# A change to a kernel

A Trainium2 kernel in Tile. Each change is traced through the code before it is run; then its result is given, and at the end why.

## The inputs

From the reference program:

~~~python
kernel_name = 'mk_xattn_ffn_d2_seqx_r4_f62e88'
~~~

The reference program's inputs, by name, type and shape:

~~~text
x: float32 [4, 1024, 256]
ctx_768: float32 [4, 64, 192]
mask_BxS2_bk0: bool [4, 64]
L0_xattn_W_q: float32 [256, 512]
L0_xattn_W_k: float32 [192, 512]
L0_xattn_W_v: float32 [192, 512]
L0_xattn_W_o: float32 [512, 256]
L0_xattn_b_o: float32 [256]
L0_ffn_Wr: float32 [256, 8]
L0_ffn_W1: float32 [8, 256, 1024]
L0_ffn_W2: float32 [8, 1024, 256]
L1_xattn_w_q: float32 [256, 1024]
L1_xattn_w_k: float32 [192, 1024]
L1_xattn_w_v: float32 [192, 1024]
L1_xattn_w_o: float32 [1024, 256]
L1_xattn_b_o: float32 [256]
L1_ffn_Wg: float32 [256, 8]
L1_ffn_W11: float32 [8, 256, 512]
L1_ffn_W12: float32 [8, 256, 512]
L1_ffn_W2: float32 [8, 512, 256]
~~~

## The kernel

This version passes the check below. Parts that the changes do not touch are left out, as marked.

~~~python
from contextlib import nullcontext
import concourse.bass as bass
import concourse.tile as tile
from concourse import mybir
from concourse.bass import ds
from concourse.masks import make_identity
F32 = mybir.dt.float32
F16 = mybir.dt.float16
BF16 = mybir.dt.bfloat16
I32 = mybir.dt.int32
U8 = mybir.dt.uint8
AF = mybir.ActivationFunctionType
ALU = mybir.AluOpType
AX = mybir.AxisListType
PSUM = bass.MemoryType.PSUM
DRAM = bass.MemoryType.DRAM
T = 4096
D = 256
NT = T // 128
E = 8
CAP = 640
HA = 384
MAXT = (2 * T + E * 127) // 128
G = 4
DX = D + 2
DV = D + E
XS = 640 // 128 + 1
RG = 8
WAVES = (2 * RG - E + 1, 2 * RG, 2 * RG, MAXT - 6 * RG + E - 1)
EPS = 1e-5
S_X = 2.0 ** 11
S_R = 2.0 ** 8
S_M = 2.0 ** 10
S_P = 2.0 ** 12
S_V = 2.0 ** 8
S_L = S_P * S_V
S_WR = S_L / S_R
S_A = 2.0 ** 10
# ... lines 39 to 43 left out
NEG = -(2.0 ** 100)
TM = {}
def tm(name, default):
    return TM.get(name, default)
class Net:
    def __init__(self, tc, a, out):
        self.tc, self.nc, self.a, self.out = tc, tc.nc, a, out
    def at(self, t, fn, *args):
        self.ev.append((t, len(self.ev), fn, args))
    def core(self, t, fn, *args):
        def go():
            with self.tc.issue_after(self.tail) if self.tail else nullcontext():
                self.tail = fn(*args).ins
        go.__name__ = fn.__name__
        self.at(t, go)
    def emit(self):
        ev, self.ev = self.ev, []
        for _, _, fn, args in sorted(ev, key=lambda x: x[:2]):
            fn(*args)
    def split(self, hi, lo, src, scale):
        nc = self.nc
        nc.scalar.activation(hi, src, AF.Copy, scale=scale)
        nc.vector.scalar_tensor_tensor(lo, src, scale, hi, ALU.mult, ALU.subtract)
    def mm3(self, out, pairs, first=True, last=True):
        nc = self.nc
        n = len(pairs)
        for i, (ah, al, bh, bl) in enumerate(pairs):
            nc.tensor.matmul(out, ah, bh, start=first and i == 0, stop=False)
            nc.tensor.matmul(out, ah, bl, start=False, stop=False)
            r = nc.tensor.matmul(out, al, bh, start=False, stop=last and i == n - 1)
        return r
    def pmm(self):
        return self.ps.tile([128, 512], F32, name="mm", tag="mm", bufs=3)
    def ptr(self):
        return self.ps.tile([128, 512], F32, name="tr", tag="tr", bufs=3)
    def pacc(self):
        return self.ps.tile([128, DV], F32, name="acc", tag="acc", bufs=2)
    def pair_rows(self, t, i):
        return t[i * 128:(i + 2) * 128, :].rearrange("(k p) d -> p k d", p=128)
    def consts(self, cp):
        nc = self.nc
        t = lambda shape, dt, name: cp.tile(shape, dt, name=name)
# ... lines 86 to 128 left out
    def ctx_setup(self, cp, st):
        nc = self.nc
        cx = st.tile([128, 2, 192], F32, name="cx")
        nc.sync.dma_start(cx, self.a["ctx_768"].rearrange("b k c -> (b k) c").rearrange("(r p) c -> p r c", p=128))
        self.cTh = cp.tile([96, 2, 256], F16, name="cTh")
        self.cTl = cp.tile([96, 2, 256], F16, name="cTl")
# ... lines 135 to 141 left out
    def router_setup(self, cp, st, w, name):
        nc = self.nc
        f = st.tile([128, 2, E], F32, name="wr" + name)
# ... lines 145 to 148 left out
        wr = cp.tile([128, 2, E], F32, name="wrc" + name)
        nc.vector.tensor_tensor(wr, f, ps[:, None, 0:E].to_broadcast([128, 2, E]), ALU.subtract)
        h = cp.tile([128, 2, E], F16, name="wrh" + name)
        l = cp.tile([128, 2, E], F16, name="wrl" + name)
        self.split(h, l, wr, S_WR)
        return wr, h, l
    def block_diagonal(self, st):
        self.bd = {}
        for n in ("kh", "kl", "vh", "vl"):
            t = self.bd[n] = st.tile([128, 4, 4, 2, 64], F16, name="bd" + n)
            self.nc.vector.memset(t[0:64, :, :, 1, :], 0.0)
            self.nc.vector.memset(t[64:128, :, :, 0, :], 0.0)
    def attn_setup(self, st, t0, dt, Mh, Ml, Vh, Vl, wq, wk, wv, wo, bo, wr, H, first=False):
        nc = self.nc
        kv, bd, s = {}, self.bd, {}
        def load():
            for n, w, shape in (("k", wk, [96, 2, 512]), ("q", wq, [128, 2, 512]), ("v", wv, [96, 2, 512]),
                                ("o", wo, [128, 4, 256])):
                f = s["f" + n] = st.tile(shape, F32, name="w" + n, tag="wf", bufs=4)
                nc.sync.dma_start(f, w.rearrange("(c p) n -> p c n", p=shape[0]))
            s["b"] = st.tile([1, DV], F32, name="bo", tag="bo")
            nc.sync.dma_start(s["b"][:, 0:D], bo[None, :])
            s["bc"] = st.tile([128, 2], F32, name="boc", tag="boc")
            nc.sync.dma_start(s["bc"], bo.rearrange("(c p) -> p c", p=128))
        def convert(n):
            for x in "hl":
                s[n + x] = st.tile([96, 2, 512], F16, name="w" + n + x, tag="w" + n + x)
            for c in range(2):
                self.split(s[n + "h"][:, c, :], s[n + "l"][:, c, :], s["f" + n][:, c, :], S_A)
        def convert_o():
            for x in "hl":
                s["o" + x] = st.tile([128, 4, DV], F16, name="wo" + x, tag="wo" + x)
                s["b" + x] = st.tile([1, DV], F16, name="bo" + x, tag="bo" + x)
            for j in (0, 2):
                self.split(s["oh"][:, j:j + 2, 0:D], s["ol"][:, j:j + 2, 0:D], s["fo"][:, j:j + 2, :], S_A)
        def woT(jj):
            if jj == 0:
                s["oT"] = st.tile([128, 4, 2, 128], F32, name="woT", tag="woT")
            ps = self.ptr()
            for j in range(2):
                for c in range(2):
                    nc.tensor.transpose(ps[:, j * 256 + c * 128:j * 256 + c * 128 + 128],
                                        s["fo"][:, 2 * jj + j, c * 128:(c + 1) * 128], self.ident)
            nc.scalar.copy(s["oT"][:, 2 * jj:2 * jj + 2].rearrange("p j c n -> p (j c n)"), ps)
        def wor():
            ps = self.pacc()
            for j in range(4):
                for c in range(2):
                    nc.tensor.matmul(ps[:, j * E:(j + 1) * E], s["oT"][:, j, c, :], wr()[:, c, :],
                                     start=c == 0, stop=c == 1)
            for c in range(2):
                nc.tensor.matmul(ps[0:1, 4 * E:5 * E], s["bc"][:, c:c + 1], wr()[:, c, :], start=c == 0, stop=c == 1)
            self.split(s["oh"][:, :, D:], s["ol"][:, :, D:], ps[:, 0:4 * E].rearrange("p (j e) -> p j e", j=4), S_A)
            nc.vector.tensor_copy(s["b"][:, D:], ps[0:1, 4 * E:5 * E])
            self.split(s["bh"], s["bl"], s["b"], S_V * S_A / 64.0 / H)
        def wqT(jj):
            if jj == 0:
                for x in "hl":
                    s["q" + x] = st.tile([128, 4, 256], F16, name="wq" + x, tag="wq" + x)
            if True:
# ... lines 209 to 214 left out
                mq = st.tile([128, 2], F32, name="mq", tag="mq", bufs=2)
                nc.vector.tensor_reduce(mq, v, AX.X, ALU.add)
                qc = st.tile([128, 2, 256], F32, name="qc", tag="qc")
# ... lines 218 to 237 left out
        def m(j, c, b0):
            ps = self.pmm()
            cs = slice(c * 128, (c + 1) * 128)
            js = slice(j * 128, (j + 1) * 128)
            self.mm3(ps[:, b0 * 128:], [(s["qh"][:, j, cs], s["ql"][:, j, cs], f(bd["kh"][:, j, b0:]), f(bd["kl"][:, j, b0:]))])
            self.split(Mh[:, b0:, c, js], Ml[:, b0:, c, js], ps[:, b0 * 128:].rearrange("p (b n) -> p b n", n=128), sm)
        def m0(c):
            ps = self.pmm()
            cs = slice(c * 128, (c + 1) * 128)
            for j in range(4):
                self.mm3(ps[:, j * 128:(j + 1) * 128],
                         [(s["qh"][:, j, cs], s["ql"][:, j, cs], f(bd["kh"][:, j, 0:1]), f(bd["kl"][:, j, 0:1]))])
            self.split(Mh[:, 0, c, :], Ml[:, 0, c, :], ps, sm)
        def vo_mm(o, j, b, cs):
            f = lambda t: t[:, j, b].rearrange("p h k -> p (h k)")
            self.mm3(o, [(f(bd["vh"]), f(bd["vl"]), s["oh"][:, j, cs], s["ol"][:, j, cs])], last=False)
            nc.tensor.matmul(o, self.row64, s["bh"][:, cs], start=False, stop=False)
            nc.tensor.matmul(o, self.row64, s["bl"][:, cs], start=False, stop=True)
        def vr(j):
            ps = self.pacc()
            for b in range(4):
                vo_mm(ps[:, b * E:(b + 1) * E], j, b, slice(D, DV))
            self.split(Vh[:, :, j, D:], Vl[:, :, j, D:], ps[:, 0:4 * E].rearrange("p (b e) -> p b e", b=4), 1.0 / S_A)
        def vo(b, jj):
            ps = self.pmm()
            for j in range(2):
                vo_mm(ps[:, j * 256:(j + 1) * 256], 2 * jj + j, b, slice(0, D))
            js = slice(2 * jj, 2 * jj + 2)
            self.split(Vh[:, b, js, 0:D], Vl[:, b, js, 0:D], ps.rearrange("p (j n) -> p j n", j=2), 1.0 / S_A)
        at = lambda t, fn, *args: self.at(t0 + t * dt, fn, *args)
# ... lines 268 to 292 left out
    def stats(self, t, xs, mv, then=None):
        nc, s = self.nc, {}
        def stat():
            s["st"] = self.sp.tile([128, 2, 6], F32, name="lnst", tag="lnst", bufs=3)
            for k, x in enumerate(xs()):
                nc.vector.bn_stats(s["st"][:, k, :], x)
        def aggr():
            for k, m in enumerate(mv()):
                nc.vector.bn_aggr(m, s["st"][:, k, :])
            if then:
                then()
        self.at(t, stat)
        self.at(t + 0.4, aggr)
    def var_pair(self, t, xs, var):
        nc = self.nc
        def one(k):
            j = self.sp.tile([128, D], BF16, name="junk", tag="junk", bufs=1)
            nm = self.sp.tile([128, 1], F32, name="lnnm", tag="lnnm", bufs=2)
            nc.scalar.activation(j, xs()[k], AF.Copy, scale=-(D ** -1.5), accum_out=nm)
            nc.scalar.activation(j, xs()[k], AF.Square, scale=D ** -0.5, bias=nm, accum_out=var()[:, k:k + 1])
        self.at(t, one, 0)
        self.at(t + 0.5, one, 1)
    def rstd(self, out, var, scale):
        nc = self.nc
        nc.gpsimd.tensor_scalar(out, var, EPS, scale ** -2, ALU.add, ALU.mult)
        nc.gpsimd.tensor_tensor(out, out, self.mhalf[:, 0:out.shape[-1]], ALU.pow)
    def xT_pair(self, t, xn, out):
        nc, s = self.nc, {}
        def tr():
            s["ps"] = self.ptr()
            v = s["ps"].rearrange("p (c t n) -> p c t n", c=2, t=2)
            for k, x in enumerate(xn()):
                for c in range(2):
                    r = nc.tensor.transpose(v[:, c, k, :], x[:, c * 128:(c + 1) * 128], self.ident)
            return r
        f = lambda t: t.rearrange("p c t n -> p (c t n)")
        def hi():
            s["h"] = self.sp.tile([128, 2, 2, 128], F16, name="xTh", tag="xTh", bufs=4)
            nc.scalar.activation(f(s["h"]), s["ps"], AF.Copy, scale=S_R)
        def lo():
            l = self.sp.tile([128, 2, 2, 128], F16, name="xTl", tag="xTl", bufs=4)
            nc.vector.scalar_tensor_tensor(f(l), s["ps"], S_R, f(s["h"]), ALU.mult, ALU.subtract)
            out(s["h"], l)
# ... lines 336 to 338 left out
    def attn_unit(self, a, t, x, rs, m, bias, acc, first, last, wr=None, lg=None, res=None, cb=None):
        nc, s = self.nc, {}
        flat = lambda t: t.rearrange("p h k -> p (h k)")
        def sim():
            s["sim"] = self.pmm()
            (xh, xl), (Mh, Ml, _, _) = x(), m()
            r = self.mm3(s["sim"], [(xh[:, c, :], xl[:, c, :], Mh[:, c, :], Ml[:, c, :]) for c in range(2)],
                         last=bias is None)
            if bias is not None:
                r = nc.tensor.matmul(s["sim"], self.onesb, bias(), start=False, stop=True)
            return r
        def mx():
            s["e"] = self.sp.tile([128, 8, 64], F32, name="e", tag="e", bufs=self.nbuf)
            nc.scalar.copy(flat(s["e"]), s["sim"])
            s["mx"] = self.sp.tile([128, 8], F32, name="mx", tag="mx", bufs=4)
            nc.vector.tensor_reduce(s["mx"], s["sim"].rearrange("p (h k) -> p h k", h=8), AX.X, ALU.max)
        def sub():
            nc.gpsimd.tensor_tensor(s["e"], s["e"], s["mx"][:, :, None].to_broadcast([128, 8, 64]), ALU.subtract)
        def exp():
            nc.scalar.activation(s["e"], s["e"], AF.Exp, scale=rs())
        def add():
            s["sm"] = self.sp.tile([128, 8], F32, name="sme", tag="sme", bufs=4)
            nc.vector.tensor_reduce(s["sm"], s["e"], AX.X, ALU.add)
            nc.vector.reciprocal(s["sm"], s["sm"])
        def mul():
            nc.gpsimd.tensor_tensor(s["e"], s["e"], s["sm"][:, :, None].to_broadcast([128, 8, 64]), ALU.mult)
        def tr():
            ef = flat(s["e"])
            s["pt"] = self.ptr()
            for j in range(4):
                r = nc.tensor.transpose(s["pt"][:, j * 128:(j + 1) * 128], ef[:, j * 128:(j + 1) * 128], self.ident)
            return r
        def hi():
            s["ph"] = self.sp.tile([128, 512], F16, name="ph", tag="ph", bufs=self.nbuf - 1)
            nc.scalar.activation(s["ph"], s["pt"], AF.Copy, scale=S_P)
        def lo():
            s["pl"] = self.sp.tile([128, 512], F16, name="pl", tag="pl", bufs=self.nbuf - 1)
            nc.vector.scalar_tensor_tensor(s["pl"], s["pt"], S_P, s["ph"], ALU.mult, ALU.subtract)
        def out():
            _, _, Vh, Vl = m()
            js = lambda j: slice(j * 128, (j + 1) * 128)
            mm = [(acc(), s["ph"][:, js(j)], s["pl"][:, js(j)], Vh[:, j, :], Vl[:, j, :]) for j in range(4)]
            if last:
                (xh, xl), (wh, wl) = x(), wr()
                mm[1:1] = [(acc()[:, D:], xh[:, c, :], xl[:, c, :], wh[:, c, :], wl[:, c, :]) for c in range(2)]
            for i, (o, ah, al, bh, bl) in enumerate(mm):
                r = self.mm3(o, [(ah, al, bh, bl)], first=first and i == 0, last=last and i == len(mm) - 1)
            return r
        def evac():
            s["y"] = self.sp.tile([128, D], F32, name="ao", tag="ao", bufs=2)
            if cb:
                nc.scalar.activation(s["y"], acc()[:, 0:D], AF.Identity, scale=1.0 / S_L, bias=cb())
            else:
                nc.scalar.activation(s["y"], acc()[:, 0:D], AF.Copy, scale=1.0 / S_L)
            nc.vector.tensor_copy(lg(), acc()[:, D:])
        def resid():
            nc.gpsimd.tensor_tensor(res(), s["y"], res(), ALU.add)
        for n, dt, fn in (("sim", 0.0, sim), ("mx", 1.5, mx), ("sub", 2.3, sub), ("exp", 3.5, exp), ("add", 4.2, add),
                          ("mul", 5.2, mul), ("tr", 8.9, tr), ("hi", 9.5, hi), ("lo", 10.1, lo), ("out", 13.1, out)):
            (self.core if n in ("sim", "tr", "out") else self.at)(t + tm(a + n, dt), fn)
        if last:
            self.at(t + tm(a + "evac", 14.6), evac)
            self.at(t + tm(a + "resid", 15.0), resid)
    def spread(self, t, dt, gen):
        gen = gen()
        done = [False]
        def step():
            if not done[0]:
                try:
                    next(gen)
                except StopIteration:
                    done[0] = True
        for k in range(70):
            self.at(t + k * dt, step)
        def finish():
            for _ in gen:
                pass
        self.at(t + 70 * dt, finish)
    def first_max(self, r, L, tag, oh=None):
        nc, rp = self.nc, self.rp
        B = [128, RG, E]
        mx = rp.tile([128, RG], F32, name="lmx" + tag, tag="lmx" + tag)
        nc.vector.tensor_reduce(mx, L, AX.X, ALU.max)
        yield
        eq = rp.tile(B, F32, name="eq", tag="eq")
# ... lines 424 to 433 left out
    def prefix(self, oh, carry):
        nc = self.nc
        cnt = self.pacc()[:, 0:RG * E].rearrange("p (t e) -> p t e", e=E)
        nc.tensor.matmul(cnt, self.triu, oh, start=True, stop=False)
        nc.tensor.matmul(cnt, self.ones, carry[:, None, :].to_broadcast([128, RG, E]), start=False, stop=False)
        for k in range(RG - 1):
            n = RG - 1 - k
            nc.tensor.matmul(cnt[:, k + 1:, :], self.ones, oh[:, k:k + 1, :].to_broadcast([128, n, E]),
                             start=False, stop=k == RG - 2)
        return cnt
    def count(self, oh, carry):
        nc = self.nc
        s = self.rp.tile([128, E], F32, name="cs", tag="cs")
        nc.vector.tensor_reduce(s, oh.rearrange("p t e -> p e t"), AX.X, ALU.add)
        nc.vector.tensor_tensor(carry, carry, s, ALU.add)
    def l0_attention(self, t0, P):
        nc, a = self.nc, self.a
        S = [dict() for _ in range(NT)]
        grp, lg = {}, {}
        xs = lambda i: grp[i // G][:, i % G, 0:D]
        mvx = lambda i: grp[i // G][:, i % G, D:DX]
        def load(g):
            grp[g] = self.sp.tile([128, G, DX], F32, name="xg", tag="xg", bufs=5)
            nc.sync.dma_start(grp[g][:, :, 0:D],
                              a["x"][g * G * 128:(g + 1) * G * 128, :].rearrange("(k p) d -> p k d", p=128))
        def var(i):
            if "v" not in S[i]:
                S[i]["v"] = self.sp.tile([128, 2], F32, name="lnv", tag="lnv", bufs=1)
            return S[i]["v"]
        def rs(i):
            r = self.sp.tile([128, 2], F32, name="lnrs", tag="lnrs", bufs=3)
            self.rstd(r, S[i]["v"], 1.0 / (S_R * S_M))
            for k in range(2):
                S[i + k]["rs"] = r[:, k:k + 1]
        def put(i, h, l):
            for k in range(2):
                S[i + k]["xT"] = (h[:, :, k, :], l[:, :, k, :])
        def acc(i):
            if "acc" not in S[i]:
                S[i]["acc"] = self.pacc()
            return S[i]["acc"]
        def store(i):
            nc.sync.dma_start(self.pair_rows(self.X1, i), grp[i // G][:, i % G:i % G + 2, :])
            nc.gpsimd.tensor_copy(self.mv1[:, i:i + 2, :], grp[i // G][:, i % G:i % G + 2, D:DX])
        def lgr(r):
            if r not in lg:
                lg[r] = self.rp.tile([128, RG, E], F32, name="lg", tag="lg", bufs=2)
            return lg[r]
# ... lines 482 to 501 left out
    def l0_route(self, lg, r):
        nc, rp = self.nc, self.rp
        B = [128, RG, E]
        R = dict(rv=rp.tile([128, RG], F32, name="rv", tag="rv"), oh=rp.tile(B, F16, name="oh", tag="oh"))
# ... lines 506 to 509 left out
        t3 = rp.tile(B, F32, name="t3", tag="t3")
        nc.vector.tensor_tensor(t3, cnt, oh, ALU.mult)
        yield
        pos = rp.tile([128, RG], F32, name="pos", tag="pos")
# ... lines 514 to 517 left out
        ge = rp.tile(B5, F32, name="ge5", tag="ge5")
        nc.vector.tensor_tensor(ge, pos[:, :, None].to_broadcast(B5), self.thr, ALU.is_gt)
        yield
        ch = rp.tile([128, RG], F32, name="ch", tag="ch")
        nc.vector.tensor_reduce(ch, ge, AX.X, ALU.add)
        yield
        lf = rp.tile([128, RG], F32, name="lf", tag="lf")
        nc.vector.scalar_tensor_tensor(lf, ch, -128.0, pos, ALU.mult, ALU.add)
        hf = rp.tile([128, RG], F32, name="hf", tag="hf")
# ... lines 527 to 536 left out
        t = lambda n: rp.tile([128, RG], F32, name=n, tag=n)
        rs = t("rs1")
# ... lines 539 to 543 left out
        nc.scalar.activation(lg, lg, AF.Exp, scale=1.0 / S_L)
# ... lines 545 to 568 left out
    def l0_table(self):
        nc = self.nc
        ps = self.pacc()
        for t in range(NT):
            nc.tensor.matmul(ps[:, 0:E * XS], self.olo[:, t, :], self.ohi[:, t, :], start=t == 0, stop=t == NT - 1)
        nc.vector.tensor_scalar(self.gidx, ps[:, 0:E * XS], 2048.0, None, ALU.add)
    def l0_experts(self, t0, P, wp, hp):
        nc, a = self.nc, self.a
        half = (0, HA), (HA, CAP)
        X = [dict() for _ in range(E)]
        def weights(e):
            s = X[e]
            for x in "hl":
                s["w1" + x] = wp.tile([128, 2, 1024], F16, name="w1" + x, tag="w1" + x)
                s["w2" + x] = wp.tile([128, 8, D], F16, name="w2" + x, tag="w2" + x)
            w1 = a["L0_ffn_W1"][e].rearrange("(c p) n -> p c n", p=128)
            w2 = a["L0_ffn_W2"][e].rearrange("(f p) n -> p f n", p=128)
            for c in range(2):
                f = wp.tile([128, 1024], F32, name="wst", tag="wst", bufs=2)
                nc.sync.dma_start(f, w1[:, c, :])
                self.split(s["w1h"][:, c, :], s["w1l"][:, c, :], f, S_W0)
            for c in range(2):
                f = wp.tile([128, 4, D], F32, name="wst", tag="wst", bufs=2)
                nc.sync.dma_start(f, w2[:, 4 * c:4 * c + 4, :])
                self.split(s["w2h"][:, 4 * c:4 * c + 4, :], s["w2l"][:, 4 * c:4 * c + 4, :], f, S_W0)
        def gather(e):
            X[e]["xr"] = []
            for k in range(5):
                xr = hp.tile([128, DX], F32, name="exr", tag="exr", bufs=5)
                nc.gpsimd.indirect_dma_start(
                    out=xr[:, :], out_offset=None, in_=self.X1,
                    in_offset=bass.IndirectOffsetOnAxis(ap=self.gidx[:, e * XS + k:e * XS + k + 1], axis=0))
                X[e]["xr"].append(xr)
        def norm(e):
            for xr in X[e]["xr"]:
                rs = hp.tile([128, 1], F32, name="ers", tag="ers", bufs=5)
                self.rstd(rs, xr[:, D + 1:D + 2], 1.0)
                nc.vector.tensor_scalar(xr[:, 0:D], xr[:, 0:D], xr[:, D:D + 1], rs, ALU.subtract, ALU.mult)
        def xT(e):
            s = X[e]
            s["xh"] = hp.tile([128, 2, CAP], F16, name="exh", tag="exh")
            s["xl"] = hp.tile([128, 2, CAP], F16, name="exl", tag="exl")
# ... lines 611 to 620 left out
        def g1(e, q):
# ... lines 622 to 624 left out
            hh = s["hh", q] = hp.tile([128, 8, HA], F16, name="hh", tag="hh")
            hl = s["hl", q] = hp.tile([128, 8, HA], F16, name="hl", tag="hl")
# ... lines 627 to 633 left out
        def g2(e, q):
            s = X[e]
            lo, hi = half[q]
            for k in range((hi - lo) // 128):
                ks = slice(k * 128, (k + 1) * 128)
                acc = self.pacc()[:, 0:D]
                self.mm3(acc, [(s["hh", q][:, f, ks], s["hl", q][:, f, ks], s["w2h"][:, f, :], s["w2l"][:, f, :])
                               for f in range(8)])
                y = hp.tile([128, DX], F32, name="ey", tag="ey", bufs=2)
                nc.gpsimd.memset(y[:, D:], 0.0)
                nc.scalar.activation(y[:, 0:D], acc, AF.Copy, scale=1.0 / (S_H0 * S_W0))
                r0 = T + (E * HA + e * (CAP - HA) if q else e * HA) + k * 128
                nc.sync.dma_start(self.EO[r0:r0 + 128, :], y)
        order = [(e, q) for e in range(E - 2) for q in range(2)] + [(e, q) for q in range(2) for e in (E - 2, E - 1)]
        t, start = t0, {}
# ... lines 649 to 660 left out
    def l1_attention(self, U, K, vp):
        nc = self.nc
        S = [dict() for _ in range(NT)]
        grp, mv, rg = {}, {}, {}
        NBT = NT // 4
        xs = lambda i: grp[i // 2][:, i % 2, 0:D]
        mvx = lambda i: grp[i // 2][:, i % 2, D:DX]
        def load_mv(b, u):
            t = []
            for n, src, shape in (("m1", self.M1, [128, 2, 512]), ("v1", self.V1, [128, 4, DV])):
                for i in range(2):
                    m = vp.tile(shape, F16, name=n + "hl"[i], tag=n + "hl"[i])
                    nc.sync.dma_start(m.rearrange("p c n -> p (c n)"), src[i, b, u])
                    t.append(m)
            mv[b, u] = t
        def load(g):
            grp[g] = self.sp.tile([128, 2, DX], F32, name="xg", tag="xg", bufs=5)
            nc.sync.dma_start(grp[g], self.pair_rows(self.X1, 2 * g))
        def gather(i):
            y = S[i]["gy"] = self.sp.tile([128, DX], F32, name="gy", tag="gy", bufs=3)
            nc.gpsimd.indirect_dma_start(
                out=y[:, :], out_offset=None, in_=self.EO[0:T + E * HA, :] if (i + 1) * 128 <= HA else self.EO,
                in_offset=bass.IndirectOffsetOnAxis(ap=self.crowi[:, i:i + 1], axis=0))
        def combine(i):
            nc.vector.scalar_tensor_tensor(xs(i), S[i]["gy"][:, 0:D], self.cfac[:, i:i + 1], xs(i), ALU.mult, ALU.add)
        def var(i):
            if "v" not in S[i]:
                S[i]["v"] = self.sp.tile([128, 2], F32, name="lnv", tag="lnv", bufs=1)
            return S[i]["v"]
        def rs(i):
            r = self.sp.tile([128, 2], F32, name="lnrs", tag="lnrs", bufs=3)
            self.rstd(r, S[i]["v"], 1.0 / (S_R * S_M))
            for k in range(2):
                S[i + k]["rs"] = r[:, k:k + 1]
        def put(i, h, l):
            for k in range(2):
                S[i + k]["xT"] = (h[:, :, k, :], l[:, :, k, :])
        def acc(i):
            if "acc" not in S[i]:
                S[i]["acc"] = self.pacc()
            return S[i]["acc"]
        def rgr(r):
            if r not in rg:
                rg[r] = self.rp.tile([128, RG, E], F32, name="lg", tag="lg", bufs=2)
            return rg[r]
        def store(i):
            dst = self.out[i * 128:(i + 2) * 128, :]
            nc.sync.dma_start(self.pair_rows(self.XN2, i)[:, :, 0:DX], grp[i // 2])
            nc.sync.dma_start(dst.rearrange("(k p) d -> p k d", p=128), grp[i // 2][:, :, 0:D])
            self.rstd(self.rs3[:, i:i + 2], grp[i // 2][:, :, D + 1], 1.0)
        def route(r):
            gates = self.rp.tile([128, RG, E], F32, name="gates", tag="gates")
            yield from self.l1_route(rgr(r), r, gates)
            nc.sync.dma_start(
                self.XN2[r * RG * 128:(r + 1) * RG * 128, DX:].rearrange("(k p) d -> p k d", p=128), gates)
        self.routed = []
        for i in range(NT):
# ... lines 718 to 724 left out
            if i % 2 == 0:
                self.at(t - 20, load, i // 2)
                self.xT_pair(t + tm("1xT", -4.0), lambda i=i: [xs(i), xs(i + 1)], lambda h, l, i=i: put(i, h, l))
                self.var_pair(t + tm("1var", -4.0), lambda i=i: [xs(i), xs(i + 1)], lambda i=i: var(i))
                self.at(t + tm("1rs", -1.0), rs, i)
            for u in range(2):
                self.attn_unit("1" if 2 * i + u < K else "2", t + u * P, lambda i=i: S[i]["xT"], lambda i=i: S[i]["rs"], lambda b=b, u=u: mv[b, u],
                               None, lambda i=i: acc(i), u == 0, u == 1, lambda: self.Wr1[1:],
                               lambda i=i: rgr(i // RG)[:, i % RG, :], lambda i=i: xs(i),
                               lambda i=i: self.cadd[:, i:i + 1])
            if i % 2 == 1:
                j = i - 1
                w = t + P + tm("1st", 16.0)
                self.stats(w, lambda j=j: [xs(j), xs(j + 1)], lambda j=j: [mvx(j), mvx(j + 1)], lambda j=j: store(j))
            if i % RG == RG - 1:
                edge = i == NT - 1
                dt = 0.1 if edge else tm("1rdt", 0.3)
                self.spread(w + 1 - 1.8 * edge, dt, lambda r=i // RG: route(r))
                self.routed.append(w + 1.2 - 1.8 * edge + 70 * dt)
    def l1_route(self, lg, r, gates):
        nc, rp = self.nc, self.rp
        B, B2 = [128, RG, E], [128, 2, RG, E]
        bc = lambda t: t[:, :, None].to_broadcast(B)
        oh2 = rp.tile(B2, F16, name="oh2", tag="oh2")
        rv2 = rp.tile([128, 2, RG], F32, name="rv2", tag="rv2")
        R = dict(oh=oh2[:, 0], rv=rv2[:, 0, :])
        yield from self.first_max(R, lg, "a")
        mx = R["mx"]
        l2 = rp.tile(B, F32, name="l2", tag="l2")
        nc.vector.scalar_tensor_tensor(l2, oh2[:, 0], NEG, lg, ALU.mult, ALU.add)
        yield
        R = dict(oh=oh2[:, 1], rv=rv2[:, 1, :])
        yield from self.first_max(R, l2, "b")
        oh = rp.tile(B, F16, name="oh12", tag="oh12")
        nc.vector.tensor_tensor(oh, oh2[:, 0], oh2[:, 1], ALU.add)
# ... lines 760 to 762 left out
        t3 = rp.tile(B2, F32, name="t3", tag="t3")
        nc.vector.tensor_tensor(t3, cnt[:, None, :, :].to_broadcast(B2), oh2, ALU.mult)
        yield
        pos = rp.tile([128, 2, RG], F32, name="pos", tag="pos")
# ... lines 767 to 769 left out
        si = rp.tile([128, 2, RG], I32, name="si", tag="si")
        nc.vector.tensor_scalar(si, pos, -1.0, None, ALU.add)
        yield
        hi = rp.tile([128, 2, RG], I32, name="shi", tag="shi")
        nc.vector.tensor_scalar(hi, si, 7, None, ALU.arith_shift_right)
        lo = rp.tile([128, 2, RG], I32, name="slo", tag="slo")
        nc.vector.tensor_scalar(lo, si, 127, None, ALU.bitwise_and)
        yield
        hf = rp.tile([128, 2, RG], F32, name="hf", tag="hf")
        nc.vector.scalar_tensor_tensor(hf, rv2, -float(T // 128), hi, ALU.mult, ALU.add)
        lf = rp.tile([128, 2, RG], F32, name="lf", tag="lf")
# ... lines 781 to 783 left out
        g.tensor_tensor(lg, lg, bc(mx), ALU.subtract)
        g.tensor_tensor(lg, lg, bc(self.rs3[:, r * RG:(r + 1) * RG]), ALU.mult)
        yield
        nc.scalar.activation(lg, lg, AF.Exp, scale=1.0 / S_L)
        yield
        sm = rp.tile([128, RG], F32, name="pm", tag="pm")
        nc.vector.tensor_reduce(sm, lg, AX.X, ALU.add)
        yield
        nc.vector.reciprocal(sm, sm)
        yield
        g.tensor_tensor(lg, lg, bc(sm), ALU.mult)
        t4 = rp.tile(B, F32, name="t4", tag="t4")
        g.tensor_tensor(t4, lg, oh, ALU.mult)
        yield
        nc.vector.tensor_reduce(sm, t4, AX.X, ALU.add)
# ... lines 799 to 801 left out
        yield
        g.tensor_tensor(gates, t4, bc(sm), ALU.mult)
        yield
        acc = self.pacc()[:, 0:256]
        n = 0
        for k in range(RG):
            t = r * RG + k
            for i in range(2):
                ol = rp.tile([128, 128], F16, name="ol", tag="ol", bufs=4)
                nc.vector.tensor_scalar(ol, self.iota[:, 0:128], lf[:, i, k:k + 1], self.tokv1[:, t:t + 1],
                                        ALU.is_equal, ALU.mult)
                oi = rp.tile([128, 256], F16, name="oi", tag="oi", bufs=4)
                nc.vector.tensor_scalar(oi, self.iota_m, hf[:, i, k:k + 1], None, ALU.is_equal)
                nc.tensor.matmul(acc, ol, oi, start=n == 0, stop=n == 2 * RG - 1)
                n += 1
                yield
        nc.vector.tensor_tensor(self.tab1, self.tab1, acc, ALU.add)
    def l1_counts(self, rp, add):
        nc = self.nc
        ps = self.pacc()
        nc.tensor.matmul(ps[:, 0:E], self.ones, self.carry1, start=True, stop=True)
        ci = rp.tile([128, E], I32, name="ci", tag="ci")
        nc.vector.tensor_scalar(ci, ps[:, 0:E], float(add), None, ALU.add)
        nc.vector.tensor_scalar(ci, ci, 7, None, ALU.arith_shift_right)
        nt = rp.tile([128, E], F32, name="nt", tag="nt")
        nc.vector.tensor_copy(nt, ci)
        return nt
    def l1_plan(self, rp, n, nt, done, name, plan):
        nc, kp = self.nc, self.kp
        B = [128, n, E]
        end = rp.tile([128, E], F32, name="end", tag="end")
        nc.vector.tensor_tensor_scan(end, self.one8, nt, 0.0, ALU.mult, ALU.add)
        adj = rp.tile([128, E], F32, name="adj", tag="adj")
# ... lines 835 to 839 left out
        ge = rp.tile(B, F32, name="ge", tag="ge")
        nc.vector.tensor_tensor(ge, it[:, :, None].to_broadcast(B), end[:, None, :].to_broadcast(B), ALU.is_ge)
        et = rp.tile([128, n], F32, name="et", tag="et")
        nc.vector.tensor_reduce(et, ge, AX.X, ALU.add)
        nc.vector.tensor_scalar(et, et, float(E - 1), None, ALU.min)
        etab = kp.tile([128, n], I32, name="etab" + name)
        nc.vector.tensor_copy(etab, et)
        ohE = kp.tile(B, F32, name="ohE" + name)
# ... lines 848 to 850 left out
        c = rp.tile([128, n], F32, name="c", tag="c")
# ... lines 852 to 856 left out
        t16 = rp.tile([128, 256], F16, name="t16", tag="t16")
        nc.vector.tensor_copy(t16, pt[:, 0:256])
        ps = self.pacc()
        for h in range(2):
            sel = rp.tile([128, n], F16, name="sel", tag="sel", bufs=2)
            nc.vector.tensor_scalar(sel, c, self.iota_p[:, h:h + 1], None, ALU.is_equal)
            nc.tensor.matmul(ps[:, 0:n], t16[:, h * 128:(h + 1) * 128], sel, start=h == 0, stop=h == 1)
        v = rp.tile([128, n], F32, name="v", tag="v")
        nc.vector.tensor_copy(v, ps[:, 0:n])
        occ = rp.tile([128, n], F32, name="occ", tag="occ")
        nc.vector.tensor_scalar(occ, v, 0.0, None, ALU.is_equal)
        g0 = rp.tile([128, n], F32, name="g0", tag="g0")
        nc.vector.tensor_scalar(g0, v, 0.0, None, ALU.is_gt)
        nc.vector.tensor_tensor(v, v, g0, ALU.subtract)
        pad = rp.tile([128, 1], F32, name="pad", tag="pad")
        nc.vector.tensor_scalar(pad, self.iota_p[:, 0:1], float(T - 2048), None, ALU.add)
        nc.vector.scalar_tensor_tensor(v, occ, pad[:, 0:1], v, ALU.mult, ALU.add)
        sidx = kp.tile([128, n], I32, name="sidx" + name)
        nc.vector.tensor_scalar(sidx, v, 2048.0, None, ALU.add)
        plan.update(etab=etab, sidx=sidx, ohE=ohE, end=end)
    def plan(self, w, plan):
        nc, n, last = self.nc, WAVES[w], w == len(WAVES) - 1
# ... lines 879 to 882 left out
        if not last:
            d = self.rp.tile([128, E], F32, name="dn", tag="dn")
# ... lines 885 to 889 left out
            else:
                self.done = self.kp.tile([128, E], F32, name="done")
                nc.vector.tensor_copy(self.done, d)
    def l1_weights(self, st, e):
        nc, a, W = self.nc, self.a, self.W
        for n, w in (("1", a["L1_ffn_W11"]), ("2", a["L1_ffn_W12"])):
            f = st.tile([128, 2, 512], F32, name="lst", tag="wst", bufs=2)
            nc.sync.dma_start(f, w[e].rearrange("(c p) n -> p c n", p=128))
            self.split(W[n + "h"][:, e], W[n + "l"][:, e], f, S_W1)
        f = st.tile([128, 4, 256], F32, name="lst", tag="wst", bufs=2)
        nc.sync.dma_start(f, a["L1_ffn_W2"][e].rearrange("(j p) n -> p j n", p=128))
        self.split(W["oh"][:, e], W["ol"][:, e], f, S_W1)
    def l1_experts(self, times, hp, plan, src, out, deep=0):
        nc, W = self.nc, self.W
        n = len(times)
        S = [dict() for _ in range(n)]
        last = {}
        def reg(t):
            ld = lambda: nc.tensor.value_load(plan["etab"][0:1, t:t + 1], min_val=0, max_val=E - 1)
            if t - 3 in last:
                with self.tc.issue_after(last[t - 3].ins):
                    S[t]["e"] = ld()
            else:
                S[t]["e"] = ld()
        def w(t, k, i):
            return W[k][:, ds(S[t]["e"], 1), i, :].rearrange("p a n -> p (a n)")
        def gather(t):
            s = S[t]
            s["xr"] = hp().tile([128, DX + E], F32, name="gx", tag="gx", bufs=3 + deep)
            nc.gpsimd.indirect_dma_start(
                out=s["xr"][:, :], out_offset=None, in_=src,
                in_offset=bass.IndirectOffsetOnAxis(ap=plan["sidx"][:, t:t + 1], axis=0))
        def rstd(t):
            S[t]["rs"] = hp().tile([128, 1], F32, name="grs", tag="grs", bufs=3)
            self.rstd(S[t]["rs"], S[t]["xr"][:, D + 1:DX], 1.0)
        def norm(t):
            x = S[t]["xr"]
            nc.vector.tensor_scalar(x[:, 0:D], x[:, 0:D], x[:, D:D + 1], S[t]["rs"], ALU.subtract, ALU.mult)
        def xT(t):
            s = S[t]
            s["ps"] = self.ptr()
            for c in range(2):
                r = nc.tensor.transpose(s["ps"][:, c * 128:(c + 1) * 128], s["xr"][:, c * 128:(c + 1) * 128], self.ident)
            return r
        def xhi(t):
            s = S[t]
            s["xh"] = hp().tile([128, 256], F16, name="gxh", tag="gxh", bufs=3 + deep)
            nc.scalar.activation(s["xh"], s["ps"][:, 0:256], AF.Copy, scale=S_X)
        def xlo(t):
            s = S[t]
            s["xl"] = hp().tile([128, 256], F16, name="gxl", tag="gxl", bufs=3 + deep)
            nc.vector.scalar_tensor_tensor(s["xl"], s["ps"][:, 0:256], S_X, s["xh"], ALU.mult, ALU.subtract)
        def gate(t):
            s = S[t]
            s["g"] = hp().tile([128, 1], F32, name="gt", tag="gt", bufs=4)
            g8 = hp().tile([128, E], F32, name="g8", tag="g8", bufs=4)
            nc.vector.tensor_tensor(g8, s["xr"][:, DX:], plan["ohE"][:, t, :], ALU.mult)
            nc.vector.tensor_reduce(s["g"], g8, AX.X, ALU.add)
        js = lambda j: slice(j * 128, (j + 1) * 128)
        sc = 1.0 / (S_X * S_W1)
        def gv(t, k):
            s = S[t]
            s[k] = self.pmm()
            return self.mm3(s[k], [(s["xh"][:, js(c)], s["xl"][:, js(c)], w(t, k + "h", c), w(t, k + "l", c))
                                   for c in range(2)])
        def silu(t):
            s = S[t]
            s["s"] = hp().tile([128, 512], F32, name="gs", tag="gs", bufs=1 + deep)
            nc.scalar.activation(s["s"], s["1"], AF.Silu, scale=sc)
        def mul(t):
            s = S[t]
            s["h"] = hp().tile([128, 512], F32, name="gh", tag="gh", bufs=2 + deep)
            nc.vector.scalar_tensor_tensor(s["h"], s["2"], sc, s["s"], ALU.mult, ALU.mult)
        def hT(t):
            s = S[t]
            s["pt"] = self.ptr()
            for j in range(4):
                r = nc.tensor.transpose(s["pt"][:, js(j)], s["h"][:, js(j)], self.ident)
            return r
        def hhi(t):
            s = S[t]
            s["hh"] = hp().tile([128, 512], F16, name="ghh", tag="ghh", bufs=2 + deep)
            nc.scalar.activation(s["hh"], s["pt"], AF.Copy, scale=S_H1)
        def hlo(t):
            s = S[t]
            s["hl"] = hp().tile([128, 512], F16, name="ghl", tag="ghl", bufs=2 + deep)
            nc.vector.scalar_tensor_tensor(s["hl"], s["pt"], S_H1, s["hh"], ALU.mult, ALU.subtract)
        def g2(t):
            s = S[t]
            s["acc"] = self.pacc()[:, 0:D]
            last[t] = self.mm3(s["acc"], [(s["hh"][:, js(j)], s["hl"][:, js(j)], w(t, "oh", j), w(t, "ol", j))
                                          for j in range(4)])
            return last[t]
        def scatter(t):
            s = S[t]
            y = hp().tile([128, D], F32, name="gyo", tag="gyo", bufs=2 + deep)
            nc.vector.tensor_scalar(y, s["acc"], s["g"][:, 0:1], 1.0 / (S_H1 * S_W1), ALU.mult, ALU.mult)
            nc.gpsimd.indirect_dma_start(
                out=out, out_offset=bass.IndirectOffsetOnAxis(ap=plan["sidx"][:, t:t + 1], axis=0),
                in_=y[:, :], in_offset=None, compute_op=ALU.add)
# ... lines 990 to 997 left out
    def build(self, upto=9):
# ... lines 999 to 1001 left out
        def pool(name, bufs=1, side=None, **kw):
            pools.append(tc.alloc_tile_pool(name=name, bufs=bufs, side=side, **kw))
            return pools[-1]
        def free(*ps):
            for p in ps:
                pools.remove(p)
                p.release()
# ... lines 1009 to 1012 left out
    def phases(self, upto, pool, free):
# ... lines 1014 to 1016 left out
        self.EO = dp.tile([T + E * CAP, DX], F32, name="EO")
        self.X1 = self.EO[0:T, :]
        self.XN2 = dp.tile([T + 128, DX + E], F32, name="XN2")
        self.M1 = dp.tile([2, 4, 2, 128, 1024], F16, name="M1")
        self.V1 = dp.tile([2, 4, 2, 128, 4 * DV], F16, name="V1")
        self.ps = pool("ps", space=PSUM)
        kp = self.kp = pool("const", side="left", **sb)
        mv = pool("mv", 1, side="right", **sb)
        st = pool("stp", side="right", **sb)
        self.sp = pool("at0", side="left", **sb)
        self.rp = pool("rt0", side="left", **sb)
        mvt = lambda: (mv.tile([128, 4, 2, 512], F16, name="mh", tag="mh"),
                       mv.tile([128, 4, 2, 512], F16, name="ml", tag="ml"),
                       mv.tile([128, 4, 4, DV], F16, name="vh", tag="vh"),
                       mv.tile([128, 4, 4, DV], F16, name="vl", tag="vl"))
        self.Mh, self.Ml, self.Vh, self.Vl = mvt()
        self.consts(kp)
        self.block_diagonal(st)
        self.attn_setup(st, 0, tm("0sd", 18.0), self.Mh, self.Ml, self.Vh, self.Vl, a["L0_xattn_W_q"], a["L0_xattn_W_k"],
                        a["L0_xattn_W_v"], a["L0_xattn_W_o"], a["L0_xattn_b_o"], lambda: self.Wr0[0], 8, True)
        self.at(-11, self.ctx_setup, kp, st)
        def small():
            self.Wr0 = self.router_setup(kp, st, a["L0_ffn_Wr"], "0")
            self.Wr1 = self.router_setup(kp, st, a["L1_ffn_Wg"], "1")
            m8 = kp.tile([1, 4, 64], U8, name="m8")
            nc.scalar.dma_start(m8, a["mask_BxS2_bk0"][None, :, :])
            mb = kp.tile([1, 4, 64], F32, name="mb")
            nc.gpsimd.tensor_scalar(mb, m8, -NEG, NEG, ALU.mult, ALU.add)
            self.mbias = kp.tile([1, 4, 512], BF16, name="mbias")
            nc.gpsimd.tensor_copy(self.mbias.rearrange("o b (h k) -> o b h k", h=8),
                                  mb[:, :, None, :].to_broadcast([1, 4, 8, 64]))
            for n in ("carry0", "carry1"):
                setattr(self, n, kp.tile([128, E], F16, name=n))
                nc.vector.memset(getattr(self, n), 0.0)
            self.tab1 = kp.tile([128, 256], F32, name="tab1")
            nc.vector.memset(self.tab1, 0.0)
            self.crowi = kp.tile([128, NT], I32, name="crowi")
            self.cfac = kp.tile([128, NT], F32, name="cfac")
            self.cadd = kp.tile([128, NT], F32, name="cadd")
            self.mv1 = kp.tile([128, NT, 2], F32, name="mv1")
            self.rs3 = kp.tile([128, NT], F32, name="rs3")
            self.gidx = kp.tile([128, E * XS], I32, name="gidx")
            zz = st.tile([128, DX + E], F32, name="zz")
            nc.gpsimd.memset(zz, 0.0)
            nc.scalar.dma_start(self.XN2[T:, :], zz)
            nc.scalar.dma_start(self.out[T:, :], zz[:, 0:D])
        self.at(-5, small)
        self.olo = self.rp.tile([128, NT, 128], F16, name="olo", bufs=1)
        self.ohi = self.rp.tile([128, NT, E * XS], F16, name="ohi", bufs=1)
# ... lines 1066 to 1068 left out
        self.l0_table()
        free(self.rp, self.sp)
        if upto < 2:
            return
        wp = pool("w0", 2, side="left", **sb)
        hp = pool("h0", 2, side="left", **sb)
        self.l0_experts(tm("0et", 22.0), tm("0eP", 26.0), wp, hp)
        def spill(u, t):
            for i in range(2):
                nc.sync.dma_start(self.M1[i, :, u].rearrange("b p n -> p b n"), t[i].rearrange("p b c n -> p b (c n)"))
                nc.sync.dma_start(self.V1[i, :, u].rearrange("b p n -> p b n"),
                                  t[2 + i].rearrange("p b j n -> p b (j n)"))
        for u in range(2):
# ... lines 1082 to 1087 left out
        def walloc():
            free(st, mv)
            w1 = pool("w1", side="right", **sb)
            self.W = W = {}
            for n in "12":
                for x in "hl":
                    W[n + x] = w1.tile([128, E, 2, 512], F16, name="w" + n + x)
            for x in "hl":
                W["o" + x] = w1.tile([128, E, 4, 256], F16, name="wo" + x)
# ... lines 1097 to 1105 left out
        self.rp = pool("rt1", side="left", **sb)
        vp = pool("vp1", 3, side="left", **sb)
        self.sp = pool("at1", side="left", **sb)
        self.nbuf = 3
        K = [int(tm(f"K{w}", 2 * RG * (w + 1) + (12, 7, 7)[w])) for w in range(3)] + [2 * NT]
# ... lines 1111 to 1120 left out
        for w in range(3):
            t, e = max(U[K[w]] + tm("ee", 0.0), self.routed[w] + 15.5), U[K[w + 1]] + tm("ee", 0.0) if w < 2 else end
            P = (e - t) / n[w]
# ... lines 1124 to 1130 left out
        def switch_pools():
            free(self.sp, vp)
            lp.append(pool("h2", 2, side="left", **sb))
# ... lines 1134 to 1138 left out
_INS = ["x", "ctx_768", "mask_BxS2_bk0", "L0_xattn_W_q", "L0_xattn_W_k", "L0_xattn_W_v", "L0_xattn_W_o",
        "L0_xattn_b_o", "L0_ffn_Wr", "L0_ffn_W1", "L0_ffn_W2", "L1_xattn_w_q", "L1_xattn_w_k", "L1_xattn_w_v",
        "L1_xattn_w_o", "L1_xattn_b_o", "L1_ffn_Wg", "L1_ffn_W11", "L1_ffn_W12", "L1_ffn_W2"]
def kernel(**inputs):
# ... lines 1143 to 1147 left out
    for name in _INS:
# ... lines 1149 to 1152 left out
        a[name] = nc.dram_tensor("in_" + name, v.shape, mybir.dt.from_np(v.dtype), kind="ExternalInput").ap()
    out = nc.dram_tensor("out_0", (T + 128, D), F32, kind="ExternalOutput").ap()
# ... lines 1155 to 1159 left out
~~~

## The check

Each version is built for the chip and then run in the instruction-level simulator with its race detector on. The run must end, and the outputs must be finite and agree with the reference within bounds. A version can fail by a data race, a semaphore race, a deadlock, NaN or inf, wrong values, a read of memory that it has not written, or a refusal by the build. The simulator fills memory that was never written with NaN and refuses most reads of bytes that still belong to an earlier tile. Tile gives a tile its slot at its first write; tiles of one tag take their slots in the order in which the code first writes them, while other ready work may be reordered; a deadlock over slots is found when the kernel is built.

## Change 1, to the kernel above

~~~diff
--- before.py
+++ after.py
@@ -336,7 +336,7 @@
         self.core(t, tr)
         self.at(t + 0.7, hi)
         self.at(t + 1.3, lo)
-    def attn_unit(self, a, t, x, rs, m, bias, acc, first, last, wr=None, lg=None, res=None, cb=None):
+    def attn_unit(self, a, t, x, rs, m, bias, acc, first, last, wr=None, lg=None, res=None, fused=False):
         nc, s = self.nc, {}
         flat = lambda t: t.rearrange("p h k -> p (h k)")
         def sim():
@@ -385,10 +385,10 @@
                 r = self.mm3(o, [(ah, al, bh, bl)], first=first and i == 0, last=last and i == len(mm) - 1)
             return r
         def evac():
-            s["y"] = self.sp.tile([128, D], F32, name="ao", tag="ao", bufs=2)
-            if cb:
-                nc.scalar.activation(s["y"], acc()[:, 0:D], AF.Identity, scale=1.0 / S_L, bias=cb())
+            if fused:
+                nc.vector.scalar_tensor_tensor(res(), acc()[:, 0:D], 1.0 / S_L, res(), ALU.mult, ALU.add)
             else:
+                s["y"] = self.sp.tile([128, D], F32, name="ao", tag="ao", bufs=2)
                 nc.scalar.activation(s["y"], acc()[:, 0:D], AF.Copy, scale=1.0 / S_L)
             nc.vector.tensor_copy(lg(), acc()[:, D:])
         def resid():
@@ -398,7 +398,8 @@
             (self.core if n in ("sim", "tr", "out") else self.at)(t + tm(a + n, dt), fn)
         if last:
             self.at(t + tm(a + "evac", 14.6), evac)
-            self.at(t + tm(a + "resid", 15.0), resid)
+            if not fused:
+                self.at(t + tm(a + "resid", 15.0), resid)
     def spread(self, t, dt, gen):
         gen = gen()
         done = [False]
@@ -661,10 +662,14 @@
     def l1_attention(self, U, K, vp):
         nc = self.nc
         S = [dict() for _ in range(NT)]
-        grp, mv, rg = {}, {}, {}
+        grp, mv, rg, mg = {}, {}, {}, {}
         NBT = NT // 4
         xs = lambda i: grp[i // 2][:, i % 2, 0:D]
-        mvx = lambda i: grp[i // 2][:, i % 2, D:DX]
+        mvx = lambda i: mvg(i // RG)[:, i % RG, 0:2]
+        def mvg(r):
+            if r not in mg:
+                mg[r] = self.rp.tile([128, RG, 2 + E], F32, name="mg", tag="mg", bufs=2)
+            return mg[r]
         def load_mv(b, u):
             t = []
             for n, src, shape in (("m1", self.M1, [128, 2, 512]), ("v1", self.V1, [128, 4, DV])):
@@ -682,7 +687,9 @@
                 out=y[:, :], out_offset=None, in_=self.EO[0:T + E * HA, :] if (i + 1) * 128 <= HA else self.EO,
                 in_offset=bass.IndirectOffsetOnAxis(ap=self.crowi[:, i:i + 1], axis=0))
         def combine(i):
-            nc.vector.scalar_tensor_tensor(xs(i), S[i]["gy"][:, 0:D], self.cfac[:, i:i + 1], xs(i), ALU.mult, ALU.add)
+            y = S[i]["gy"][:, 0:D]
+            nc.scalar.activation(y, y, AF.Identity, scale=self.cfac[:, i:i + 1], bias=self.cadd[:, i:i + 1])
+            nc.vector.tensor_tensor(xs(i), xs(i), y, ALU.add)
         def var(i):
             if "v" not in S[i]:
                 S[i]["v"] = self.sp.tile([128, 2], F32, name="lnv", tag="lnv", bufs=1)
@@ -705,14 +712,12 @@
             return rg[r]
         def store(i):
             dst = self.out[i * 128:(i + 2) * 128, :]
-            nc.sync.dma_start(self.pair_rows(self.XN2, i)[:, :, 0:DX], grp[i // 2])
+            nc.sync.dma_start(self.pair_rows(self.XN2, i)[:, :, 0:D], grp[i // 2][:, :, 0:D])
             nc.sync.dma_start(dst.rearrange("(k p) d -> p k d", p=128), grp[i // 2][:, :, 0:D])
-            self.rstd(self.rs3[:, i:i + 2], grp[i // 2][:, :, D + 1], 1.0)
         def route(r):
-            gates = self.rp.tile([128, RG, E], F32, name="gates", tag="gates")
-            yield from self.l1_route(rgr(r), r, gates)
+            yield from self.l1_route(rgr(r), r, mvg(r)[:, :, 1], mvg(r)[:, :, 2:])
             nc.sync.dma_start(
-                self.XN2[r * RG * 128:(r + 1) * RG * 128, DX:].rearrange("(k p) d -> p k d", p=128), gates)
+                self.XN2[r * RG * 128:(r + 1) * RG * 128, D:].rearrange("(k p) d -> p k d", p=128), mvg(r))
         self.routed = []
         for i in range(NT):
             t, P = U(2 * i), U(2 * i + 1) - U(2 * i)
@@ -731,7 +736,7 @@
                 self.attn_unit("1" if 2 * i + u < K else "2", t + u * P, lambda i=i: S[i]["xT"], lambda i=i: S[i]["rs"], lambda b=b, u=u: mv[b, u],
                                None, lambda i=i: acc(i), u == 0, u == 1, lambda: self.Wr1[1:],
                                lambda i=i: rgr(i // RG)[:, i % RG, :], lambda i=i: xs(i),
-                               lambda i=i: self.cadd[:, i:i + 1])
+                               True)
             if i % 2 == 1:
                 j = i - 1
                 w = t + P + tm("1st", 16.0)
@@ -741,7 +746,7 @@
                 dt = 0.1 if edge else tm("1rdt", 0.3)
                 self.spread(w + 1 - 1.8 * edge, dt, lambda r=i // RG: route(r))
                 self.routed.append(w + 1.2 - 1.8 * edge + 70 * dt)
-    def l1_route(self, lg, r, gates):
+    def l1_route(self, lg, r, var, gates):
         nc, rp = self.nc, self.rp
         B, B2 = [128, RG, E], [128, 2, RG, E]
         bc = lambda t: t[:, :, None].to_broadcast(B)
@@ -781,8 +786,10 @@
         nc.vector.tensor_copy(lf, lo)
         yield
         g = nc.gpsimd
+        rs = rp.tile([128, RG], F32, name="rs3", tag="rs3")
+        self.rstd(rs, var, 1.0)
         g.tensor_tensor(lg, lg, bc(mx), ALU.subtract)
-        g.tensor_tensor(lg, lg, bc(self.rs3[:, r * RG:(r + 1) * RG]), ALU.mult)
+        g.tensor_tensor(lg, lg, bc(rs), ALU.mult)
         yield
         nc.scalar.activation(lg, lg, AF.Exp, scale=1.0 / S_L)
         yield
@@ -1054,7 +1061,6 @@
             self.cfac = kp.tile([128, NT], F32, name="cfac")
             self.cadd = kp.tile([128, NT], F32, name="cadd")
             self.mv1 = kp.tile([128, NT, 2], F32, name="mv1")
-            self.rs3 = kp.tile([128, NT], F32, name="rs3")
             self.gidx = kp.tile([128, E * XS], I32, name="gidx")
             zz = st.tile([128, DX + E], F32, name="zz")
             nc.gpsimd.memset(zz, 0.0)
~~~

### Trace

1. The hunks in order.
   - `attn_unit`: `cb` becomes `fused`; the fused `evac` adds `acc` straight into `res()`, skipping tag "ao" and `resid`.
   - `l1_attention`: `mvx` moves from `grp` columns D:DX to a new tag "mg", `[128, RG, 2 + E]`, bufs=2.
   - `combine`: a ScalarE Identity in place on `gy` (scale `cfac`, bias `cadd`), then a VectorE add.
   - `store`: sends only 0:D to XN2 and drops the `rs3` write.
   - `route`: passes slices of `mg` and stores columns D: from `mg`; tag "gates" goes.
   - Call site: `True` replaces the `cadd` lambda.
   - `l1_route`: computes the reciprocal deviation itself into tag "rs3".
   - `phases`: const tile `rs3` goes.

2. Does adding `cadd` before the attention rather than after it change values? Before: x1 = x + cfac·gy, then x1 + acc/S_L + cadd. After: x1' = x + cfac·gy + cadd, then x1' + acc/S_L. The residual sums agree provided acc is unchanged. `cadd[:, i:i+1]` is one number per token, equal over all D columns. Variance ignores such a shift. The router weight is centred by `nc.vector.tensor_tensor(wr, f, ps[:, None, 0:E]..., ALU.subtract)`, so xT @ wr should ignore it, if `ps` holds the column mean (lines 145 to 148 left out). For the similarities, `nc.vector.tensor_reduce(mq, v, AX.X, ALU.add)` sums the q weights over D and lines 218 to 237, left out, should subtract it. The old kernel never subtracted a mean from x before `xT_pair`, so centring had to live in the weights for its layer norm to agree with the reference. On that ground the shift cancels.

3. Is the new `combine` legal and ordered? `gather(i)` fills all DX columns of `gy`; the ACTIVATE reads and writes columns 0:256 in place, with `[128,1]` float32 pointers. The Trainium skill on ScalarE gives `func(scale * in + bias)` with scale and bias as per-partition pointers. `cfac` was already read here; `cadd` was read as a bias later in the same token's unit. Its writer lies in left-out lines of layer 0 routing. Tile tracks DMA to ScalarE to VectorE on `gy` and `xs(i)`. The add has two SBUF inputs, both starting at partition 0.

4. The fused `evac`: `scalar_tensor_tensor(res(), acc()[:, 0:D], 1.0 / S_L, res(), ALU.mult, ALU.add)` takes one PSUM input and one SBUF input. The Trainium skill on PSUM allows VectorE at most one PSUM tensor input, so this is within the rule. The output equals an input exactly, element for element. `lg()` is still copied from `acc()[:, D:]`. For i=0, emission is at 14.6 after the second unit's start; `out` is at 13.1, and stats come at `w` = +16.0 after the odd tile's second unit. The earlier transposes and var reads of `xs(i)` precede it. `resid` at 15.0 is skipped only when fused, so nobody reads a missing `s["y"]`. Layer 0's call is left out; its text is not in the diff, so a `cb=` there cannot be checked, though the printed default was `None`.

5. Who writes every byte of `mg` before it is read? For round 0, pairs (0,1) through (6,7) write `[:, i, 0:2]` through `bn_aggr`, covering rows 0..7. Gates fill `[:, :, 2:]` by `g.tensor_tensor(gates, t4, bc(sm), ALU.mult)` over `[128,8,8]`. The DMA then sends `[128, 8, 10]` to XN2 columns D:, which number DX+E−D = 10. Shapes match. In a middle round, i=13 gives `i // RG` = 1 and index 5; the last, i=31, gives round 3, index 7.

6. The edge round starts its generator at w − 0.8, before `aggr` at w + 0.4. Can `self.rstd(rs, var, 1.0)` be emitted before the pair (30,31) is aggregated? Steps are 0.1 apart, so the read must come at step 12 or later; `first_max` and other yields are partly left out, preventing a full count. The old read of `rs3` sat in the same generator step, with no yield between it and the place of the new `rstd`, and its writer ran in `then()` inside the same `aggr` event. Program order relative to the event is therefore the same. An early read would have met unwritten `rs3` columns 30 and 31 in a version that passes, so the step falls after `aggr`.

7. The operand of `rstd`: `var` is `mvg(r)[:, :, 1]`, shape `[128, 8]` at a 10-element step; out is `[128, 8]`; `self.mhalf[:, 0:8]` must be at least 8 wide. Its declaration is left out. Layer 0's routing makes `rs = t("rs1")` of `[128, RG]`, which suggests an 8-wide use, not shown. All operands are SBUF, so GpSimd may touch them.

8. Can bufs=2 on "mg" lock up? Order of first writes is rounds 0, 1, 2, 3. Round 2's first `aggr` follows tile 17, ten tiles or twenty units after round 0's `w`; route 0 is emitted by `w + 1 + 70*0.3` = w + 22. The unit period is left out, but even slightly over one per unit suffices. "lg" has two slots too, first written at `evac`, a little earlier, and lives nearly to the gates. The extra life of "mg" is the table matmuls and the final DMA. No cycle appears: route 0 needs nothing from round 2.

9. Do gathered rows match the consumer? `gx` column D is the mean, D+1 the variance, DX: the gates; `mg` order is mean, var, gates. Statistics and stored x both come after the residual, so they agree. The mean and variance now arrive with the gates DMA, which the gather already needed. Rows T: still come from `zz`. Column ranges 0:D and D: are disjoint and cover the row.

10. Space: `mg` takes 640 bytes and "rs3" 32, while "gates" frees 256, the const `rs3` 128 and "ao" 2048 in at1. The rt1 growth is a few hundred bytes. No printed read of `self.rs3` remains.

11. Weighing: the riskiest new access is the edge route's read of variances for tiles 30 and 31, closed by the old `bc(self.rs3[...])` in the same step. What remains are left-out lines: the width of `mhalf`, the centring in `wqT`, layer 0's call. The likely outcome is a pass, with wrong values next if the centring were incomplete.

Verdict before the run: it passes the check (chance of passing: 88 in 100).

### Result

The version passed the check.

## Why change 1 passed

A near version read memory that it had not written, or went out of bounds:

~~~text
RuntimeError: Attempt to read data for sbuf tensor mg_12240 (id: 1742) accessed memory that's potentially conflicting with
  - mg_8439 (line 671, 
~~~

From that version to this one:

~~~diff
--- before.py
+++ after.py
@@ -716,7 +716,5 @@
             nc.sync.dma_start(dst.rearrange("(k p) d -> p k d", p=128), grp[i // 2][:, :, 0:D])
         def route(r):
-            rs = self.rp.tile([128, RG], F32, name="rs3", tag="rs3")
-            self.rstd(rs, mvg(r)[:, :, 1], 1.0)
-            yield from self.l1_route(rgr(r), r, rs, mvg(r)[:, :, 2:])
+            yield from self.l1_route(rgr(r), r, mvg(r)[:, :, 1], mvg(r)[:, :, 2:])
             nc.sync.dma_start(
                 self.XN2[r * RG * 128:(r + 1) * RG * 128, D:].rearrange("(k p) d -> p k d", p=128), mvg(r))
@@ -749,5 +747,5 @@
                 self.spread(w + 1 - 1.8 * edge, dt, lambda r=i // RG: route(r))
                 self.routed.append(w + 1.2 - 1.8 * edge + 70 * dt)
-    def l1_route(self, lg, r, rs, gates):
+    def l1_route(self, lg, r, var, gates):
         nc, rp = self.nc, self.rp
         B, B2 = [128, RG, E], [128, 2, RG, E]
@@ -789,4 +787,6 @@
         yield
         g = nc.gpsimd
+        rs = rp.tile([128, RG], F32, name="rs3", tag="rs3")
+        self.rstd(rs, var, 1.0)
         g.tensor_tensor(lg, lg, bc(mx), ALU.subtract)
         g.tensor_tensor(lg, lg, bc(rs), ALU.mult)
~~~

The easiest place to break was the last round's read of the variances in "mg". `self.spread(w + 1 - 1.8 * edge, ...)` starts the route at w − 0.8 when `edge` is true, while `aggr`, which writes `mvx(30)` and `mvx(31)`, is emitted at w + 0.4. A read in the generator's first steps is therefore traced before that write.

What keeps it right is the position of `self.rstd(rs, var, 1.0)`: inside `l1_route`, after many yields, beside `bc(rs)`. At 0.1 per step it needs at least 12 earlier steps. Only seven yields before it are printed, one in each of the two `first_max` calls and five in `l1_route`, so a full count rests on left-out lines; the evidence is that the kernel before the change read `self.rs3`, written in the same `aggr` event, at the same place and passed.

The near version placed `self.rstd(rs, mvg(r)[:, :, 1], 1.0)` before the first yield of `route`, so it was traced at w − 0.8. Tiles 30 and 31 had no statistics yet. With `bufs=2`, round 3's tile likely takes the slot of round 1's, and the message says the read of `mg_12240` met bytes still belonging to `mg_8439`. That these are rounds 3 and 1 is likely, not printed. The rule is the check's: most reads of bytes that still belong to an earlier tile are refused, this one among them.

On a chip. No chip run of this version is shown, and a pass in the simulator leaves that open.

The trace in hindsight. The forecast was right. Step 6 decided it: it names the edge round and argues from the old `rs3` read in the same generator step, written within the same `aggr` event. Recounted, w − 0.8 to w + 0.4 is 1.2, or 12 steps of 0.1. The pass settles the doubts on the width of `mhalf`, the slots of "mg" and the centring, within the check's bounds. Steps 2, 3, 4, 6, 7 and 8 rested partly on left-out lines; step 6 also leaned on the earlier version passing rather than a full count of yields.

To carry over. When statistics move to a rotating tile and a generator starts before the event that writes them, count the steps from its start to the first read against the writer's time, above all for a last round with its own start and step.
